# Low-half weight flag and the order of the sync engine's waits and conditional loads at the start of the FFN phase

A Trainium2 kernel in raw Bass, reviewed for correctness before it was run.

## The reference

~~~python
import numpy as np
import jax
import jax.numpy as jnp
def _softmax(x, axis=-1):
    return jax.nn.softmax(x, axis=axis)
def _gelu(x):
    return jax.nn.gelu(x, approximate=True)
def _silu(x):
    return jax.nn.silu(x)
def _sigmoid(x):
    return jax.nn.sigmoid(x)
def _layernorm(x, axis=-1, eps=1e-05):
    m = jnp.mean(x, axis=axis, keepdims=True)
    v = jnp.var(x, axis=axis, keepdims=True)
    return (x - m) / jnp.sqrt(v + eps)
def _scatter_add(tgt, idx, src, axis=0):
    return tgt.at[idx].add(src)
def _segment_sum(src, seg, n):
    return jax.ops.segment_sum(src, seg, n)
kernel_name = 'mk_seq_postln_d1_jaxref_r4_3ed2c7'
def setup_inputs(seed: int=0):
    np.random.seed(seed)
    _w = jnp.asarray
    def _L0_attn_setup():
        import jax, jax.numpy as jnp
        import numpy as np
        N_EMBD = 512
        N_HEADS = 16
        HEAD_DIM = N_EMBD // N_HEADS
        THETA = 10000.0
        def _rope_tables(seq_len, head_dim):
            inv = 1.0 / THETA ** (jnp.arange(0, head_dim, 2, dtype=jnp.float32) / head_dim)
            pos = jnp.arange(seq_len, dtype=jnp.float32)
            freqs = jnp.outer(pos, inv)
            return (jnp.cos(freqs)[None, :, None, :], jnp.sin(freqs)[None, :, None, :])
        def _apply_rope(t, cos, sin):
            B, S, H, D = t.shape
            tr = t.reshape(B, S, H, D // 2, 2)
            x0, x1 = (tr[..., 0], tr[..., 1])
            r0 = x0 * cos - x1 * sin
            r1 = x0 * sin + x1 * cos
            return jnp.stack([r0, r1], axis=-1).reshape(B, S, H, D)
        key = jax.random.key(seed)
        ks = jax.random.split(key, 9)
        B, S, E = (4, 512, N_EMBD)
        scale = 1.0 / np.sqrt(E)
        inp = {'x': jax.random.normal(ks[0], (B, S, E), dtype=jnp.float32), 'Wq': jax.random.normal(ks[1], (E, E), dtype=jnp.float32) * scale, 'bq': jnp.zeros((E,), dtype=jnp.float32), 'Wk': jax.random.normal(ks[2], (E, E), dtype=jnp.float32) * scale, 'bk': jnp.zeros((E,), dtype=jnp.float32), 'Wv': jax.random.normal(ks[3], (E, E), dtype=jnp.float32) * scale, 'bv': jnp.zeros((E,), dtype=jnp.float32), 'Wo': jax.random.normal(ks[4], (E, E), dtype=jnp.float32) * scale, 'bo': jnp.zeros((E,), dtype=jnp.float32)}
        return inp
    _L0_attn_in = _L0_attn_setup()
    def _L0_ffn_setup():
        import jax, jax.numpy as jnp
        import numpy as np
        HIDDEN = 512
        INTER = 1408
        B, S = (2, 512)
        def _ternary(key, shape):
            return jax.random.randint(key, shape, -1, 2).astype(jnp.float32)
        key = jax.random.key(seed)
        ks = jax.random.split(key, 7)
        x = jax.random.normal(ks[0], (B, S, HIDDEN), dtype=jnp.float32)
        gate_w = _ternary(ks[1], (INTER, HIDDEN))
        up_w = _ternary(ks[2], (INTER, HIDDEN))
        down_w = _ternary(ks[3], (HIDDEN, INTER))
        gate_s = jax.random.uniform(ks[4], (INTER,), minval=0.01, maxval=0.1, dtype=jnp.float32)
        up_s = jax.random.uniform(ks[5], (INTER,), minval=0.01, maxval=0.1, dtype=jnp.float32)
        down_s = jax.random.uniform(ks[6], (HIDDEN,), minval=0.01, maxval=0.1, dtype=jnp.float32)
        return {'x': x, 'gate_w': gate_w, 'up_w': up_w, 'down_w': down_w, 'gate_s': gate_s, 'up_s': up_s, 'down_s': down_s}
    _L0_ffn_in = _L0_ffn_setup()
    _d = {'L0_attn_x': _L0_attn_in['x'], 'L0_attn_Wq': _L0_attn_in['Wq'], 'L0_attn_bq': _L0_attn_in['bq'], 'L0_attn_Wk': _L0_attn_in['Wk'], 'L0_attn_bk': _L0_attn_in['bk'], 'L0_attn_Wv': _L0_attn_in['Wv'], 'L0_attn_bv': _L0_attn_in['bv'], 'L0_attn_Wo': _L0_attn_in['Wo'], 'L0_attn_bo': _L0_attn_in['bo'], 'L0_ffn_gate_w': _L0_ffn_in['gate_w'], 'L0_ffn_up_w': _L0_ffn_in['up_w'], 'L0_ffn_down_w': _L0_ffn_in['down_w'], 'L0_ffn_gate_s': _L0_ffn_in['gate_s'], 'L0_ffn_up_s': _L0_ffn_in['up_s'], 'L0_ffn_down_s': _L0_ffn_in['down_s']}
    _x0 = _d['L0_attn_x']
    _d['L0_attn_x'] = jax.random.normal(jax.random.fold_in(jax.random.key(seed), 1), (8, 1024, 512), dtype=_x0.dtype)
    del _x0
    return _d
def reference(L0_attn_x, L0_attn_Wq, L0_attn_bq, L0_attn_Wk, L0_attn_bk, L0_attn_Wv, L0_attn_bv, L0_attn_Wo, L0_attn_bo, L0_ffn_gate_w, L0_ffn_up_w, L0_ffn_down_w, L0_ffn_gate_s, L0_ffn_up_s, L0_ffn_down_s):
    def _L0_attn_ref(x, Wq, bq, Wk, bk, Wv, bv, Wo, bo):
        import jax, jax.numpy as jnp
        import numpy as np
        N_EMBD = 512
        N_HEADS = 16
        HEAD_DIM = N_EMBD // N_HEADS
        THETA = 10000.0
        def _rope_tables(seq_len, head_dim):
            inv = 1.0 / THETA ** (jnp.arange(0, head_dim, 2, dtype=jnp.float32) / head_dim)
            pos = jnp.arange(seq_len, dtype=jnp.float32)
            freqs = jnp.outer(pos, inv)
            return (jnp.cos(freqs)[None, :, None, :], jnp.sin(freqs)[None, :, None, :])
        def _apply_rope(t, cos, sin):
            B, S, H, D = t.shape
            tr = t.reshape(B, S, H, D // 2, 2)
            x0, x1 = (tr[..., 0], tr[..., 1])
            r0 = x0 * cos - x1 * sin
            r1 = x0 * sin + x1 * cos
            return jnp.stack([r0, r1], axis=-1).reshape(B, S, H, D)
        B, S, E = x.shape
        H, D = (N_HEADS, HEAD_DIM)
        q = (x @ Wq.T + bq).reshape(B, S, H, D)
        k = (x @ Wk.T + bk).reshape(B, S, H, D)
        v = (x @ Wv.T + bv).reshape(B, S, H, D)
        cos, sin = _rope_tables(S, D)
        q = _apply_rope(q, cos, sin)
        k = _apply_rope(k, cos, sin)
        qk = jnp.einsum('bshd,bstd->bsht', q, k) / jnp.sqrt(jnp.float32(D))
        att = jax.nn.softmax(qk, axis=-1)
        out = jnp.einsum('bsht,bstd->bshd', att, v)
        out = jnp.swapaxes(out, 1, 2).reshape(B, S, E)
        return out @ Wo.T + bo
    def _L0_ffn_ref(x, gate_w, up_w, down_w, gate_s, up_s, down_s):
        import jax, jax.numpy as jnp
        import numpy as np
        HIDDEN = 512
        INTER = 1408
        B, S = (2, 512)
        def _ternary(key, shape):
            return jax.random.randint(key, shape, -1, 2).astype(jnp.float32)
        b, s, h = x.shape
        xf = x.reshape(b * s, h)
        g = jnp.einsum('th,ih->ti', xf, gate_w) * gate_s
        u = jnp.einsum('th,ih->ti', xf, up_w) * up_s
        hdn = jax.nn.silu(g) * u
        out = jnp.einsum('ti,hi->th', hdn, down_w) * down_s
        return out.reshape(b, s, -1)
    x = L0_attn_x
    x = _layernorm(x + _L0_attn_ref(x, L0_attn_Wq, L0_attn_bq, L0_attn_Wk, L0_attn_bk, L0_attn_Wv, L0_attn_bv, L0_attn_Wo, L0_attn_bo), axis=-1)
    x = _layernorm(x + _L0_ffn_ref(x, L0_ffn_gate_w, L0_ffn_up_w, L0_ffn_down_w, L0_ffn_gate_s, L0_ffn_up_s, L0_ffn_down_s), axis=-1)
    return x
_drawn_inputs = setup_inputs
def setup_inputs(seed=0):
    import zlib
    import numpy as np
    out = dict(_drawn_inputs(seed))
    spreads = {'L0_attn_bq': (0.0, 0.1),
     'L0_attn_bk': (0.0, 0.1),
     'L0_attn_bv': (0.0, 0.1),
     'L0_attn_bo': (0.0, 0.1)}
    factors = {}
    for name, (base, spread) in spreads.items():
        noise = np.random.default_rng([zlib.crc32(name.encode()), seed]).standard_normal(out[name].shape)
        drawn = base * np.exp(spread * noise) if base else spread * noise
        out[name] = jnp.asarray(drawn.astype(out[name].dtype))
    for name, factor in factors.items():
        out[name] = (out[name] * factor).astype(out[name].dtype)
    return out
~~~

## The kernel before

This version passed the check below.

Parts that the change does not touch are left out, as marked.

~~~python
from contextlib import ExitStack
import concourse.bass as bass
from concourse import mybir
ALU = mybir.AluOpType
ACT = mybir.ActivationFunctionType
AX = mybir.AxisListType
F32 = mybir.dt.float32
F32R = mybir.dt.float32r
P = 128
E = 512
H = 16
D = E // H
KE = E // P
C = 4
B4 = 4
A8 = 8
I = B4 * A8
Q32 = 32
INTER = 1408
NJ = INTER // P
CHUNK = 2 * KE * P + E
FFN = NJ * CHUNK
EPS = 1e-5
SCALE = float(D) ** -0.5
# ... lines 25 to 36 left out
def tile_of(i, u, lag, count):
    m, half, par = 2 * i + (u - lag), i + (u - lag) // 2, (u - lag) % 2
    if isinstance(m, int) and not 0 <= m < count:
        return None
    return m, half, par
class Shared:
    def __init__(self, nc, ctx):
        def sb(name, shape, dt=F32):
            return ctx.enter_context(nc.sbuf_tensor(name, shape, dt))
        def sem(name):
            return ctx.enter_context(nc.semaphore(name))
        self.inexact = sb("inexact", [P, 1], mybir.dt.int32)
        self.wide = sb("wide", [P, 2, 4, E])
        self.w_hi = sb("w_hi", [P, 4, KE * E], F32R)
# ... lines 51 to 53 left out
        self.banks = [ctx.enter_context(nc.psum_tensor(name, [P, E], F32)) for name in ("bank_0", "bank_1")]
        self.xr_loaded = [sem(f"xr_loaded{u}") for u in range(2)]
        self.cols_loaded, self.first_loaded, self.second_loaded = (
            sem("cols_loaded"), sem("first_loaded"), sem("second_loaded"))
        self.x1_stored = [sem(f"x1_stored{u}") for u in range(2)]
        self.x1_cols_stored = [sem(f"x1_cols_stored{u}") for u in range(2)]
        self.f_hi_stored, self.f_lo_stored = sem("f_hi_stored"), sem("f_lo_stored")
        self.c_loaded, self.gu_done = sem("c_loaded"), sem("gu_done")
# ... lines 62 to 92 left out
def attention_phase(nc, shared, x_cols, x_rows, rope, w_qkvo, biases, ffn_w, scales, down_s, eye, head_mask, x1,
                    x1_cols, ffn_hi, ffn_lo):
    TILES = x_cols.shape[0]
    LAGS = 8
    SLABS = TILES // 2
    SLAB = FFN // SLABS
    assert SLAB * SLABS == FFN
    with ExitStack() as ctx:
        def sb(name, shape, dt=F32):
            return ctx.enter_context(nc.sbuf_tensor(name, shape, dt))
        def bank(name):
            return ctx.enter_context(nc.psum_tensor(name, [P, E], F32))
        def sem(name):
            return ctx.enter_context(nc.semaphore(name))
# ... lines 107 to 145 left out
        lo_top = sb("lo_top", [P, SLABS])
        lo_top1 = sb("lo_top1", [P, 2])
        ps_qkv = shared.banks + [bank("ps_v")]
        ps_s, ps_p, ps_vt, ps_a, ps_o = bank("ps_s"), bank("ps_p"), bank("ps_vt"), bank("ps_a"), bank("ps_o")
# ... lines 150 to 155 left out
        res_loaded = [sem(f"res_loaded{u}") for u in range(2)]
        x1_stored, x1_cols_stored = shared.x1_stored, shared.x1_cols_stored
        f_loaded, f_hi_done, f_lo_done = sem("f_loaded"), sem("f_hi_done"), sem("f_lo_done")
        f_hi_stored, f_lo_stored = shared.f_hi_stored, shared.f_lo_stored
# ... lines 160 to 177 left out
        def _(sp):
# ... lines 179 to 193 left out
            def rows_of_next_phase():
                for v in range(2):
                    sp.wait_ge(x1_stored[v], 16 * 2)
                    sp.wait_ge(x1_cols_stored[v], 16 * C * 2)
                sp.wait_ge(w_lo_done, 4 * KE)
                sp.dma_start(shared.wide[:, 1], x1_cols[0:4].rearrange("t f e q c -> (f e) t (q c)"))\
# ... lines 200 to 212 left out
            def step(i, u):
# ... lines 214 to 240 left out
                if t := tile_of(i, u, 7, TILES):
                    n, half, par = t
                    sp.wait_ge(x1_done, n + 1)
                    sp.dma_start(x1[n], x1_out[:, par]).then_inc(x1_stored[par], 16)
                    sp.wait_ge(x1_turned, n + 1)
                    for q in range(C):
                        sp.dma_start(x1_cols[n, :, :, q].rearrange("f e c -> e f c"),
                                     x1_turn[32 * q:32 * q + 32, par].rearrange("e f k r -> e f (k r)"))\
                          .then_inc(x1_cols_stored[par], 16)
            steps(sp, step, LAGS, TILES, LAGS)
        @block.tensor
# ... lines 252 to 397 left out
        def _(pool):
# ... lines 399 to 402 left out
            pool.wait_ge(power_set, 1)
            def step(i, u):
                if t := tile_of(i, u, 0, TILES):
                    n, half, par = t
                    if not (isinstance(n, int) and n == 0):
                        pool.wait_ge(xhi_done, n + 1)
                        pool.tensor_tensor(xc_lo[:, par], xc[:, par], xc_hi[:, par].bitcast(F32), ALU.subtract)\
                            .then_inc(xlo_done, 1)
                if isinstance(i, int) and 2 * i + u == TILES + 1:
                    pool.wait_ge(proj_done[2], TILES)
                    for t in range(4):
                        pool.wait_ge(shared.xThi_done, t + 1)
                        pool.tensor_tensor(shared.columns_lo(0)[:, t], shared.first_columns()[:, t],
                                           shared.columns_hi(0)[:, t].bitcast(F32), ALU.subtract)\
                            .then_inc(shared.xTlo_done, 1)
                if t := tile_of(i, u, 4, TILES):
                    n, half, par = t
                    if isinstance(n, int) and n == 0:
                        pool.wait_ge(const_loaded, 16 * 6)
                    pool.wait_ge(res_loaded[par], 16 * (half + 1))
                    at_least(pool, y_done, n - 1)
                    pool.tensor_tensor(res_bo[:, par], res[:, par], bias[:, 3], ALU.add).then_inc(res_added, 1)
                if t := tile_of(i, u, 5, TILES):
                    n, half, par = t
                    pool.wait_ge(aggr_done, n + 1)
                    pool.tensor_tensor(rstd[:, par:par + 1], mean_var[:, par, 1:2], power[:, :], ALU.pow)\
                        .then_inc(rstd_ready, 1)
                if t := tile_of(i, u, 1, TILES):
                    n, half, par = t
                    pool.wait_ge(rot_loaded[par], 16 * (half + 1))
                    for w in range(2):
                        pool.wait_ge(biased[w], n + 1)
                        at_least(pool, rotated[w], n)
                        pool.tensor_tensor(qk_cos[:, w].rearrange("p (h d) -> p h d", h=H),
                                           qk_in[:, w].rearrange("p (h d) -> p h d", h=H),
                                           rot[:, par, 0].unsqueeze(1).to_broadcast([P, H, D]), ALU.mult)\
                            .then_inc(cos_done[w], 1)
                    pool.wait_ge(cos_done[0], n + 1)
                    pool.wait_ge(sin_done[0], n + 1)
                    at_least(pool, turned[0], n)
                    pool.tensor_tensor(qk_rot[:, 0], qk_cos[:, 0], qk_sin[:, 0], ALU.add).then_inc(rotated[0], 1)
                if u == 0 and (t := tile_of(i, u, 2, TILES)):
                    slab = t[1]
                    pool.wait_ge(f_hi_done, slab + 1)
                    at_least(pool, f_lo_stored, 16 * slab)
                    at_least(pool, lo_seen, slab)
                    pool.tensor_tensor(f_lo[:, :], f_raw[:, :], f_hi[:, :].bitcast(F32), ALU.subtract)\
                        .then_inc(f_lo_done, 1)
                if isinstance(i, int) and 2 * i + u == TILES + 2:
                    pool.wait_ge(lo_reduced, 1)
                    pool.partition_all_reduce(lo_top1[:, 1:2], lo_top1[:, 0:1], P, bass.bass_isa.ReduceOp.max)\
                        .then_inc(lo_joined, 1)
            steps(pool, step, LAGS, TILES, LAGS)
        @block.vector
        def _(dve):
            def by_head(rows):
                return rows.rearrange("p (h d) -> p h d", h=H)
            def add_bias(w, n, out):
                dve.wait_ge(proj_done[w], n + 1)
                dve.tensor_tensor(out, ps_qkv[w][:, :], bias[:, w], ALU.add).then_inc(biased[w], 1)
            for w in range(4):
                if w == 3:
                    dve.wait_ge(const_loaded, 16 * 6)
                    add_bias(0, 0, qk_in[:, 0])
                    add_bias(1, 0, qk_in[:, 1])
                for k in range(KE):
                    dve.wait_ge(w_hi_done, KE * w + k + 1)
                    dve.tensor_tensor(w_lo[:, w, k], w_raw[:, w % 2, k], w_hi[:, w, k].bitcast(F32),
                                      ALU.subtract).then_inc(w_lo_done, 1)
            dve.memset(ps_s[:, :], 0.0).then_inc(idle_cleared, 1)
            def sines(w, n, par):
                dve.wait_ge(biased[w], n + 1)
                dve.tensor_tensor(qk_sin[:, w].rearrange("p (h k two) -> p h k two", h=H, two=2),
                                  qk_in[:, w].rearrange("p (h k two) -> p h k two", h=H, two=2)[:, :, :, ::-1],
                                  rot[:, par, 1].rearrange("p (k two) -> p k two", two=2).unsqueeze(1)
                                  .to_broadcast([P, H, D // 2, 2]), ALU.mult).then_inc(sin_done[w], 1)
            def step(i, u):
                now1, now3, now4, now5 = (tile_of(i, u, lag, TILES) for lag in (1, 3, 4, 5))
                if now3:
                    n, half, par = now3
                    scores = ps_s[:, :].rearrange("p (g t) -> p g t", t=H)
                    dve.wait_ge(scores_done, n + 1)
                    dve.tensor_reduce(top[:, :], scores, AX.X, ALU.max).then_inc(max_done, 1)
                if now5:
                    n, half, par = now5
                    dve.wait_ge(o_done, n + 1)
                    dve.wait_ge(res_added, n + 1)
                    dve.tensor_tensor(y[:, par], ps_o[:, :], res_bo[:, par], ALU.add).then_inc(y_done, 1)
                if now3:
                    n, half, par = now3
                    dve.wait_ge(max_done, n + 1)
                    dve.tensor_tensor(prob[:, par], scores, top[:, :].unsqueeze(2).to_broadcast([P, A8 * C, H]),
                                      ALU.subtract).then_inc(sub_done, 1)
                if now5:
                    n, half, par = now5
                    dve.wait_ge(y_done, n + 1)
                    dve.bn_stats(stats[:, :], y[:, par]).then_inc(stats_done, 1)
                if now4:
                    n, half, par = now4
                    dve.wait_ge(ahi_done, n + 1)
                    at_least(dve, stats_done, 2 * (n - 1) + 1)
                    dve.tensor_tensor(aT_lo[:, par].rearrange("p b r -> p (b r)"), ps_a[:, :],
                                      aT_hi[:, par].rearrange("p b r -> p (b r)").bitcast(F32), ALU.subtract)\
                       .then_inc(alo_done, 1)
                if now5:
                    n, half, par = now5
                    if isinstance(n, int):
                        dve.wait_ge(stats_done, 2 * n + 1)
                    dve.bn_aggr(mean_var[:, par], stats[:, :]).then_inc(stats_done, 1)
                if now3:
                    n, half, par = now3
                    dve.wait_ge(exp_done, n + 1)
                    dve.tensor_reduce(total[:, :], prob[:, par], AX.X, ALU.add).then_inc(sum_done, 1)
                if now5:
                    n, half, par = now5
                    dve.wait_ge(stats_done, 2 * n + 2)
                    dve.tensor_scalar(mean_var[:, par, 1:2], mean_var[:, par, 1:2], EPS, None, ALU.add)\
                       .then_inc(aggr_done, 1)
                if now1:
                    n, half, par = now1
                    at_least(dve, rotated[0], n)
                    at_least(dve, cos_done[0], n)
                    if not (isinstance(n, int) and n == 0):
                        add_bias(0, n, qk_in[:, 0])
                if now3:
                    n, half, par = now3
                    dve.wait_ge(sum_done, n + 1)
                    dve.reciprocal(over[:, :], total[:, :]).then_inc(over_done, 1)
                if now1:
                    n, half, par = now1
                    dve.wait_ge(rot_loaded[par], 16 * (half + 1))
                    sines(0, n, par)
                if now3:
                    n, half, par = now3
                    dve.wait_ge(over_done, n + 1)
                    at_least(dve, probT_done, n)
                    dve.tensor_tensor(probN[:, :].rearrange("p c t a -> p a c t"),
                                      prob[:, par].rearrange("p (a c) t -> p a c t", a=A8),
                                      over[:, :].rearrange("p (a c) -> p a c", a=A8).unsqueeze(3)
                                      .to_broadcast([P, A8, C, H]), ALU.mult).then_inc(prob_done, 1)
                if now1:
                    n, half, par = now1
                    at_least(dve, rotated[1], n)
                    at_least(dve, cos_done[1], n)
                    if not (isinstance(n, int) and n == 0):
                        add_bias(1, n, qk_in[:, 1])
                if now5:
                    n, half, par = now5
                    dve.wait_ge(rstd_ready, n + 1)
                    at_least(dve, x1_stored[par], 16 * half)
                    dve.tensor_scalar(x1_out[:, par], y[:, par], mean_var[:, par, 0:1], rstd[:, par:par + 1],
                                      ALU.subtract, ALU.mult).then_inc(x1_done, 1)
                if now1:
                    n, half, par = now1
                    sines(1, n, par)
                if now5:
                    n, half, par = now5
                    dve.wait_ge(x1_done, n + 1)
                    at_least(dve, x1_cols_stored[par], 16 * C * half)
                    dve.transpose(x1_turn[:, par].rearrange("p f k r -> p k f r"),
                                  x1_out[:, par].rearrange("p (k f e) -> p k f e", k=KE, f=KE))\
                       .then_inc(x1_turned, 1)
                if now1:
                    n, half, par = now1
                    at_least(dve, turned[2], n)
                    add_bias(2, n, v_in[:, :])
                    at_least(dve, scores_done, n - 1)
                    dve.wait_ge(rotated[0], n + 1)
                    dve.transpose(qT[:, par].rearrange("p i h -> p h i"), by_head(qk_rot[:, 0])).then_inc(turned[0], 1)
                    dve.wait_ge(cos_done[1], n + 1)
                    dve.wait_ge(sin_done[1], n + 1)
                    at_least(dve, turned[1], n)
                    dve.tensor_tensor(qk_rot[:, 1], qk_cos[:, 1], qk_sin[:, 1], ALU.add).then_inc(rotated[1], 1)
                    at_least(dve, vt_done, n - 1)
                    dve.wait_ge(biased[2], n + 1)
                    dve.transpose(vT[:, par].rearrange("p b h a -> p h b a"),
                                  v_in[:, :].rearrange("p (h b a) -> p h b a", h=H, b=B4)).then_inc(turned[2], 1)
                    dve.wait_ge(rotated[1], n + 1)
                    at_least(dve, k_spread, n)
                    dve.transpose(kT[:, :].rearrange("p i h -> p h i"), by_head(qk_rot[:, 1])).then_inc(turned[1], 1)
                if u == 0 and (t := tile_of(i, u, 2, TILES)):
                    slab = t[1]
                    dve.wait_ge(f_lo_done, slab + 1)
                    dve.tensor_reduce(lo_top[:, bass.ds(slab, 1)], f_lo[:, :].bitcast(F32), AX.X, ALU.max,
                                      apply_absolute_value=True).then_inc(lo_seen, 1)
                if isinstance(i, int) and 2 * i + u == TILES + 1:
                    dve.wait_ge(lo_seen, SLABS)
                    dve.tensor_reduce(lo_top1[:, 0:1], lo_top[:, :], AX.X, ALU.max).then_inc(lo_reduced, 1)
                if isinstance(i, int) and 2 * i + u == TILES + 3:
                    dve.wait_ge(lo_joined, 1)
                    dve.tensor_scalar(shared.inexact[:, :], lo_top1[:, 1:2], 0.0, None, ALU.is_gt)\
                       .then_inc(flag_set, 1)
            steps(dve, step, LAGS, TILES, LAGS)
            dve.wait_ge(flag_set, 1)
def ffn_phase(nc, shared, x1, x1_cols, ffn_hi, ffn_lo, out):
    inexact = shared.inexact
    TILES = x1.shape[0]
    BLOCKS = x1.shape[0] // 4
    T4 = 4
    SLABS = ffn_hi.shape[0]
    x1_cols_blocks = x1_cols.rearrange("(m t) f e q c -> m t (f e) (q c)", t=T4)
    x1_blocks = x1.rearrange("(m t) p e -> m p t e", t=T4)
    out_blocks = out.rearrange("(m t) p e -> m t p e", t=T4)
    with ExitStack() as ctx:
        def sb(name, shape, dt=F32):
            return ctx.enter_context(nc.sbuf_tensor(name, shape, dt))
        def bank(name):
            return ctx.enter_context(nc.psum_tensor(name, [P, E], F32))
        def sem(name):
            return ctx.enter_context(nc.semaphore(name))
        wf = sb("wf", [P, 2, NJ - 2, CHUNK], F32R)
        wf_hi, wf_lo = ([shared.w_lo[:, half, 0:CHUNK], shared.w_lo[:, 2 + half, 0:CHUNK]]
                        + [wf[:, half, j] for j in range(NJ - 2)] for half in range(2))
        gu_scale, dscale = shared.gu_scale, shared.dscale
        xr = shared.wide
        xt_raw = sb("xt_raw", [P, 2, C, KE, Q32])
        xT_hi = [shared.columns_hi(half) for half in range(2)]
        xT_lo = [shared.columns_lo(half) for half in range(2)]
        act_g = sb("act_g", [P, E])
        hid = sb("hid", [P, E])
        hid_hi, hid_lo = (shared.w_lo[:, 2 * part:2 * part + 2, CHUNK:CHUNK + E] for part in range(2))
        z = sb("z", [P, T4, E])
        st = sb("st", [P, T4, 6])
        mv = sb("mv", [P, T4, 2])
        rs = sb("rs", [P, T4])
        pw = sb("pw", [P, T4])
        pair_bank = [[bank("ps_g"), bank("ps_u")], shared.banks]
        acc = [bank(f"acc{t}") for t in range(T4)]
        hi_loaded = [None, shared.second_loaded] + [sem(f"hi_loaded{j}") for j in range(2, NJ)]
        lo_loaded = [None] + [sem(f"lo_loaded{j}") for j in range(1, NJ)]
        c_loaded, pw_set = shared.c_loaded, sem("pw_set")
        xr_loaded = shared.xr_loaded
        out_stored = sem("out_stored")
        gu_done, silu_done, hid_done, hhi_done, hlo_done, down_done = (
            shared.gu_done, sem("silu_done"), sem("hid_done"), sem("hhi_done"), sem("hlo_done"), sem("down_done"))
        xThi_done, xTlo_done = shared.xThi_done, shared.xTlo_done
        xt_loaded = [sem(f"xt_loaded{u}") for u in range(2)]
        acc_read, z_added, st_done, mv_done, rs_done, z_done = (
            sem("acc_read"), sem("z_added"), sem("st_done"), sem("mv_done"), sem("rs_done"), sem("z_done"))
        SPLIT_AT = {6: 0, 7: 1, 8: 2, 9: 3}
        def slot(u, j):
            return pair_bank[(NJ * u + j) % 2]
        def next_block(i, u):
            block = tile_of(i, u, 0, BLOCKS)
            return None if block and isinstance(block[0], int) and block[0] == 0 else block
        LAGS = 2
        PEEL = 4
        block = ctx.enter_context(nc.Block())
        @block.sync
        def _(sp):
            def load_columns(m, half, t):
                if not (isinstance(m, int) and T4 * m + t < T4 + 2):
                    at_least(sp, xThi_done, T4 * m + t - 1)
                    at_least(sp, xTlo_done, T4 * m + t - 1)
                sp.dma_start(xt_raw[:, t % 2].rearrange("p q k r -> p (q k r)"), x1_cols_blocks[m, t])\
                  .then_inc(xt_loaded[t % 2], 16)
            sp.wait_ge(shared.f_hi_stored, 16 * SLABS)
            sp.wait_ge(shared.f_lo_stored, 16 * SLABS)
            hi_parts[1] = first_parts[-1]
            for j in range(2, NJ):
                hi_parts[j] = load_chunk(sp, wf_hi[j], ffn_hi, j, hi_loaded[j])
            with sp.If(sp.value_load(inexact[0:1, 0:1], min_val=0, max_val=1)):
                for j in range(1, NJ):
                    lo_parts[j] = load_chunk(sp, wf_lo[j], ffn_lo, j, lo_loaded[j])
            for v in range(2):
                sp.wait_ge(shared.x1_stored[v], 16 * (TILES // 2))
                sp.wait_ge(shared.x1_cols_stored[v], 16 * C * (TILES // 2))
            def step(i, u):
                if t := tile_of(i, u, 0, BLOCKS):
                    m, half, par = t
                    if not (isinstance(m, int) and m == 0):
                        at_least(sp, z_added, T4 * (m - 1))
                        sp.dma_start(xr[:, par], x1_blocks[m]).then_inc(xr_loaded[par], 16)
                        for t in range(T4):
                            load_columns(m, half, t)
                if t := tile_of(i, u, 2, BLOCKS):
                    m, half, par = t
                    for r in range(T4):
                        sp.wait_ge(z_done, T4 * m + r + 1)
                        sp.dma_start(out_blocks[m, r], z[:, r]).then_inc(out_stored, 16)
            steps(sp, step, PEEL, BLOCKS, LAGS)
            sp.wait_ge(out_stored, 16 * T4 * BLOCKS)
        @block.tensor
        def _(pe):
            def products(with_lo):
                def gate_up(i, u, j):
                    m, half, par = tile_of(i, u, 1, BLOCKS)
                    if j == 0:
                        pe.wait_ge(xThi_done, T4 * m + T4)
                        pe.wait_ge(xTlo_done, T4 * m + T4)
                    if isinstance(m, int) and m == 0:
                        if j == 0:
                            return
                        pe.wait_ge(hi_loaded[j], 16 * hi_parts[j])
                        if with_lo:
                            pe.wait_ge(lo_loaded[j], 16 * lo_parts[j])
                    at_least(pe, silu_done, NJ * m + j - 1)
                    at_least(pe, hid_done, NJ * m + j - 1)
                    gate_up_products(pe, slot(u, j), xT_hi[par], xT_lo[par], wf_hi[j], wf_lo[j], with_lo, gu_done)
                def down(i, u, lag, j):
                    m, half, par = tile_of(i, u, lag, BLOCKS)
                    hp = (NJ * par + j) % 2
                    pe.wait_ge(hhi_done, NJ * m + j + 1)
                    pe.wait_ge(hlo_done, NJ * m + j + 1)
                    wd = slice(2 * KE * P, CHUNK)
                    for r in range(T4):
                        rows = slice(r * P, (r + 1) * P)
                        if j == 0:
                            at_least(pe, acc_read, T4 * (m - 1) + r + 1)
                        pe.matmul(acc[r][:, :], hid_hi[:, hp, rows], wf_hi[j][:, wd], start=(j == 0), stop=False)
                        if with_lo:
                            pe.matmul(acc[r][:, :], hid_hi[:, hp, rows], wf_lo[j][:, wd], start=False, stop=False)
                        last = pe.matmul(acc[r][:, :], hid_lo[:, hp, rows], wf_hi[j][:, wd],
                                         start=False, stop=(j == NJ - 1))
                    last.then_inc(down_done, 1)
                def step(i, u):
                    for j in range(NJ):
                        if tile_of(i, u, 1, BLOCKS):
                            gate_up(i, u, j)
                        if j == 0 and tile_of(i, u, 2, BLOCKS):
                            down(i, u, 2, NJ - 1)
                        if j > 0 and tile_of(i, u, 1, BLOCKS):
                            down(i, u, 1, j - 1)
                steps(pe, step, PEEL, BLOCKS, LAGS)
            with pe.If(pe.value_load(inexact[0:1, 0:1], min_val=0, max_val=1)):
                products(True)
            with pe.Else():
                products(False)
        @block.scalar
        def _(act):
            act.wait_ge(c_loaded, 32)
            def hidden(i, u, j):
                m, half, par = tile_of(i, u, 1, BLOCKS)
                c = NJ * m + j
                hp = (NJ * par + j) % 2
                act.wait_ge(gu_done, c + 1)
                at_least(act, hid_done, c)
                act.activation(act_g[:, :], slot(u, j)[0][:, :], ACT.Silu,
                               scale=gu_scale[:, 0, j:j + 1]).then_inc(silu_done, 1)
                act.wait_ge(hid_done, c + 1)
                at_least(act, down_done, c - 1)
                act.activation(hid_hi[:, hp], hid[:, :], ACT.Copy).then_inc(hhi_done, 1)
            def step(i, u):
                for j in range(NJ):
                    if tile_of(i, u, 1, BLOCKS):
                        hidden(i, u, j)
                    if j in SPLIT_AT and (block := next_block(i, u)):
                        m, half, par = block
                        t = SPLIT_AT[j]
                        act.wait_ge(xt_loaded[t % 2], 16 * (2 * (m - 1) + t // 2 + 1))
                        at_least(act, gu_done, NJ * (m - 1))
                        act.activation(xT_hi[par][:, t], xt_raw[:, t % 2], ACT.Copy).then_inc(xThi_done, 1)
            steps(act, step, PEEL, BLOCKS, LAGS)
        @block.gpsimd
        def _(pool):
            pool.memset(pw[:, :], -0.5).then_inc(pw_set, 1)
            pool.wait_ge(pw_set, 1)
            def step(i, u):
                if t := tile_of(i, u, 2, BLOCKS):
                    m, half, par = t
                    for r in range(T4):
                        pool.wait_ge(acc_read, T4 * m + r + 1)
                        pool.wait_ge(xr_loaded[par], 16 * (half + 1))
                        pool.tensor_tensor(z[:, r], z[:, r], xr[:, par, r], ALU.add).then_inc(z_added, 1)
                    pool.wait_ge(mv_done, m + 1)
                    pool.tensor_tensor(rs[:, :], mv[:, :, 1], pw[:, :], ALU.pow).then_inc(rs_done, 1)
            steps(pool, step, PEEL, BLOCKS, LAGS)
        @block.vector
        def _(dve):
            dve.wait_ge(c_loaded, 32)
            def hidden(i, u, j):
                m, half, par = tile_of(i, u, 1, BLOCKS)
                c = NJ * m + j
                hp = (NJ * par + j) % 2
                dve.wait_ge(silu_done, c + 1)
                at_least(dve, hhi_done, c)
                at_least(dve, hlo_done, c)
                dve.scalar_tensor_tensor(out=hid[:, :], in0=slot(u, j)[1][:, :],
                                         scalar=gu_scale[:, 1, j:j + 1], in1=act_g[:, :],
                                         op0=ALU.mult, op1=ALU.mult).then_inc(hid_done, 1)
                dve.wait_ge(hhi_done, c + 1)
                if j == 3:
                    at_least(dve, st_done, 8 * (m - 1) + 4)
                dve.tensor_tensor(hid_lo[:, hp], hid[:, :], hid_hi[:, hp].bitcast(F32), ALU.subtract)\
                   .then_inc(hlo_done, 1)
            def read_sums(m):
                dve.wait_ge(down_done, NJ * (m + 1))
                for r in range(T4):
                    at_least(dve, out_stored, 16 * T4 * m)
                    dve.tensor_tensor(z[:, r], acc[r][:, :], dscale[:, :], ALU.mult).then_inc(acc_read, 1)
            def stats_of(m):
                for r in range(T4):
                    dve.wait_ge(z_added, T4 * m + r + 1)
                    dve.bn_stats(st[:, r], z[:, r]).then_inc(st_done, 1)
            def moments(m):
                if isinstance(m, int):
                    dve.wait_ge(st_done, 8 * m + 4)
                for r in range(T4):
                    dve.bn_aggr(mv[:, r], st[:, r]).then_inc(st_done, 1)
                dve.wait_ge(st_done, 8 * m + 8)
                dve.tensor_scalar(mv[:, :, 1], mv[:, :, 1], EPS, None, ALU.add).then_inc(mv_done, 1)
            def normalise(m):
                dve.wait_ge(rs_done, m + 1)
                for r in range(T4):
                    dve.tensor_scalar(z[:, r], z[:, r], mv[:, r, 0:1], rs[:, r:r + 1],
                                      ALU.subtract, ALU.mult).then_inc(z_done, 1)
            def step(i, u):
                for j in range(NJ):
                    if tile_of(i, u, 1, BLOCKS):
                        hidden(i, u, j)
                    if t := tile_of(i, u, 2, BLOCKS):
                        if j == 0:
                            read_sums(t[0])
                        if j == 2:
                            stats_of(t[0])
                        if j == 3:
                            moments(t[0])
                        if j == 5:
                            normalise(t[0])
                    if j in SPLIT_AT and (block := next_block(i, u)):
                        m, half, par = block
                        t = SPLIT_AT[j]
                        dve.wait_ge(xThi_done, T4 * m + t + 1)
                        dve.tensor_tensor(xT_lo[par][:, t], xt_raw[:, t % 2], xT_hi[par][:, t].bitcast(F32),
                                          ALU.subtract).then_inc(xTlo_done, 1)
            steps(dve, step, PEEL, BLOCKS, LAGS)
hi_parts, lo_parts, first_parts = {}, {}, []
def post_ln_layer(nc, x_cols, x_rows, rope, w_qkvo, biases, ffn_w, scales, down_s, eye, head_mask, out):
    tiles = x_cols.shape[0]
    x1 = nc.dram_tensor("x1_rows", [tiles, P, E], F32, kind="Internal").ap()
    x1_cols = nc.dram_tensor("x1_cols", [tiles, KE, Q32, C, KE * Q32], F32, kind="Internal").ap()
    ffn_hi = nc.dram_tensor("ffn_hi", [tiles // 2, P, 2 * FFN // tiles], F32, kind="Internal").ap()
    ffn_lo = nc.dram_tensor("ffn_lo", [tiles // 2, P, 2 * FFN // tiles], F32, kind="Internal").ap()
    with ExitStack() as ctx:
        shared = Shared(nc, ctx)
        attention_phase(nc, shared, x_cols, x_rows, rope, w_qkvo, biases, ffn_w, scales, down_s, eye, head_mask, x1,
                        x1_cols, ffn_hi, ffn_lo)
        ffn_phase(nc, shared, x1, x1_cols, ffn_hi, ffn_lo, out)
def kernel(**inputs):
    import numpy as np
    import concourse.bacc as bacc
    from concourse import mybir as mb
    from concourse.bass_utils import run_bass_kernel_spmd
    x = np.asarray(inputs["L0_attn_x"])
    NB, S, _ = x.shape
    TB = S // P
    con = np.ascontiguousarray
    by_tile = x.reshape(NB, TB, A8, B4, C, E).transpose(0, 1, 4, 3, 2, 5).reshape(NB * TB, P, E)
    by_row = x.reshape(NB, H, TB, A8, E).transpose(0, 2, 1, 3, 4).reshape(NB * TB, P, E)
    T = lambda name: np.asarray(inputs[name]).T
    square = lambda w: w.reshape(KE, P, E).transpose(1, 0, 2)
    gate = T("L0_ffn_gate_w").reshape(KE, P, NJ, P).transpose(1, 2, 0, 3).reshape(P, NJ, KE * P)
    up = T("L0_ffn_up_w").reshape(KE, P, NJ, P).transpose(1, 2, 0, 3).reshape(P, NJ, KE * P)
    down = T("L0_ffn_down_w").reshape(NJ, P, E).transpose(1, 0, 2)
    slabs = NB * TB // 2
    ffn = np.concatenate([gate, up, down], axis=2).reshape(P, slabs, FFN // slabs).transpose(1, 0, 2)
    inv = (1.0 / np.float32(10000.0) ** (np.arange(0, D, 2, dtype=np.float32) / np.float32(D))).astype(np.float32)
# ... lines 860 to 864 left out
    arrays = {
# ... lines 866 to 874 left out
        "head_mask": con(np.tile(np.eye(A8, dtype=np.float32), (H, 1))),
    }
    nc = bacc.Bacc("TRN2", target_bir_lowering=False, num_devices=1)
    args = [nc.dram_tensor(name, a.shape, mb.dt.from_np(a.dtype), kind="ExternalInput").ap()
            for name, a in arrays.items()]
    out = nc.dram_tensor("out", (NB * TB, P, E), mb.dt.float32, kind="ExternalOutput").ap()
# ... lines 881 to 884 left out
~~~

## The change

The kernel splits each FFN weight into a float32r high part and a low remainder, and in `ffn_phase` runs the low-part products only when the flag `inexact` is set. This version sets the flag with `ALU.is_ge` against 0.0, so the low-part loads and the `products(True)` branch run for the given weights too. The waits for the attention phase's `x1` and `x1_cols` stores move ahead of the conditional loads. No low chunk is then written to SBUF while a store from the previous phase may still be reading there.

~~~diff
--- before.py
+++ after.py
@@ -589,9 +589,9 @@
                     dve.wait_ge(lo_seen, SLABS)
                     dve.tensor_reduce(lo_top1[:, 0:1], lo_top[:, :], AX.X, ALU.max).then_inc(lo_reduced, 1)
                 if isinstance(i, int) and 2 * i + u == TILES + 3:
                     dve.wait_ge(lo_joined, 1)
-                    dve.tensor_scalar(shared.inexact[:, :], lo_top1[:, 1:2], 0.0, None, ALU.is_gt)\
+                    dve.tensor_scalar(shared.inexact[:, :], lo_top1[:, 1:2], 0.0, None, ALU.is_ge)\
                        .then_inc(flag_set, 1)
             steps(dve, step, LAGS, TILES, LAGS)
             dve.wait_ge(flag_set, 1)
 def ffn_phase(nc, shared, x1, x1_cols, ffn_hi, ffn_lo, out):
@@ -660,14 +660,14 @@
             sp.wait_ge(shared.f_lo_stored, 16 * SLABS)
             hi_parts[1] = first_parts[-1]
             for j in range(2, NJ):
                 hi_parts[j] = load_chunk(sp, wf_hi[j], ffn_hi, j, hi_loaded[j])
+            for v in range(2):
+                sp.wait_ge(shared.x1_stored[v], 16 * (TILES // 2))
+                sp.wait_ge(shared.x1_cols_stored[v], 16 * C * (TILES // 2))
             with sp.If(sp.value_load(inexact[0:1, 0:1], min_val=0, max_val=1)):
                 for j in range(1, NJ):
                     lo_parts[j] = load_chunk(sp, wf_lo[j], ffn_lo, j, lo_loaded[j])
-            for v in range(2):
-                sp.wait_ge(shared.x1_stored[v], 16 * (TILES // 2))
-                sp.wait_ge(shared.x1_cols_stored[v], 16 * C * (TILES // 2))
             def step(i, u):
                 if t := tile_of(i, u, 0, BLOCKS):
                     m, half, par = t
                     if not (isinstance(m, int) and m == 0):
~~~

## The check

The check is the build for the chip, then a run in the instruction-level simulator with its race detector on. The run must end, and the outputs must be finite and agree with the reference within bounds. The ways it can end:

A. it passes
B. a data race: two accesses to the same memory (SBUF, PSUM or DRAM) that nothing orders, a PSUM bank conflict among them
C. a semaphore race: a wait that different increments can meet, or an increment or clear that is not ordered with a wait and can change what the wait sees
D. deadlock or hang: instructions wait on each other for ever, whether the build finds the cycle, the simulator stops, or the run times out
E. NaN or inf turns up in an output or on the way
F. wrong values: finite, but they differ from the reference by more than the check allows
G. a read of memory that was never written or still holds another tile's data, or an access out of bounds
H. the build refuses the kernel: no space, an operand or instruction that the hardware rules do not allow, or a check of the builder such as low-precision accumulation
I. the chip stops the program with an error

## The review, before the run

**What changes at run time.** The drawn gate, up and down weights are -1, 0 or 1. `f_lo = f_raw - f_hi` is therefore zero, and the old flag was 0. Now `max|lo| >= 0` holds on every partition and the flag is 1, inside `max_val=1`. SP takes its `If`, and PE runs `products(True)` instead of `products(False)`. Both branches were already built, so the builder sees little that is new. What matters is code that did not run before.

**Low-chunk destinations.** The generator gives `wf_lo` (half=1) as `w_lo[:, 1]`, `w_lo[:, 3]`, then `wf[:, 1, 0..8]`.
- Chunk 0 has no entry in `lo_loaded` and is not loaded here. It must come in during the attention phase with `first_loaded`. That code is not shown, but `first_parts[-1]` being chunk 1's high count fits a list that ends after high 0 and low 0.
- Chunk 1 overwrites the low half of Wo. The last Wo product ends in `o_done`, which DVE waits for before the last `y`, so the block's end orders the load after it. The flag itself relies on the same block end: DVE waits on `flag_set`, and SP and PE then read `inexact` with no semaphore.
- Chunks 2 to 10 land in `wf`'s second half, 55,296 bytes per partition, over freed attention tensors. Engine accesses to those finished before the block ended. The asynchronous readers left are the stores from `x1_out` and `x1_turn` and the `f_hi`/`f_lo` stores, and SP waits for all of them before the `If`.

**The moved waits.** The targets are 16·32 = 512 on `x1_stored[v]` and 16·4·32 = 2048 on `x1_cols_stored[v]`. With 64 tiles, each parity issues 32 row stores and 128 column stores, so the counts are exact. All were issued in the attention block, so no cycle arises. The DMA engines page says only the full completion count shows that a transfer has finished, and these are full counts. The high loads still precede these waits, as in the version that passed.

**Disjoint uses of w_lo.** `hid_hi` and `hid_lo` use columns 1536:2048, while the chunks use 0:1536. The DMA into `w_lo[:, 3, 0:CHUNK]` does not touch them.

**Counts.** `lo_loaded[j]` has its own semaphore per chunk. PE waits for `16 * lo_parts[j]`, the full total, in block 0 before the first use. `down` uses chunk j only after that `gate_up`. Block 0, chunk 0 is done in the attention phase, hence the `return`. `down_done` rises once per chunk on the hid_lo × wf_hi product in either branch.

**DRAM order.** In `ffn_phase`, `ffn_lo` is read after `f_lo_stored` reaches 16·SLABS = 512.

**PSUM.** In `down`, only the first product at j == 0 has `start=True`; the extra product accumulates in the same bank. This is the `first_mm` rule of the PSUM page. `acc_read` still guards reuse, and the bank alternation is unchanged.

**Deadlock.** PE at j = 1 waits for `lo_loaded[1]`. SP issues that load after waits that do not depend on FFN progress. SP's next loads wait for `z_added`, which follows PE's work on earlier blocks. PE issues half again as many products in the FFN, which costs time but creates no new dependency.

**Numerics.** Low parts are exact zeros, so the extra products add 0 and the outputs match the old ones. The compare writes 1 into an int32 tile, as `is_gt` would have. No unwritten data enters if every low chunk is loaded.

**Least trusted place.** The low loads into memory left over from the attention phase deserve the least trust. This is their first execution, and an attention DMA or late reader in the omitted lines could still overlap `wf[:, 1]`. The unseen load of low chunk 0 comes second: if absent, `w_lo[:, 1]` would still hold Wk's remainder and the values would be slightly off.

Chances: A 82%, B 8%, C 2%, D 2%, E 1%, F 2%, G 1%, H 1%, I 1%.

Forecast: A.

## The result

The version passed the check.

## An earlier try

An earlier version of this change failed with a data race:

~~~text
RaceCondition: Single-core race (core 0)
WRITE(wf) without proper synchronization with prior op READ(x1_turn) that updates x1_cols_stored0 to 2000, but this WRITE only waited on x1_cols_stored0 >= 1984. Both are SDMA packets (numbered per (queue, engine) ring, over the whole run, in the order their producers registered them): prior is packets on HWDGE queue of SP (qSPDynamicHW) engines 0,1,2,3,4,5,6,7,8,9,10,11,12,13,14,15 (#632 on engine 0); current is packets on HWDGE queue of SP (qSPDynamicHW) engines 0,1,2,3,4,5,6,7,8,9,10,11,12,13,14,15 (#692 on engine 0): the two DMAs spray these bytes over their engines differently (or the sim [cut]
Prior Instruction I-362 :  SP DMACopy wait:S[x1_turned]>=63 out=[dt.float32@x1_cols_set+4063232:[[512, 32], [16384, 4], [1, 128]]] in=[dt.float32@x1_turn_set:[[1024, 32], [128, 4], [1, 128]]] queue=qSPDynamicHW mode=Copy oob_is_err=True cce_op=AluOpType.bypass single_packet=False ant_dge_precooked=True  update:S[x1_cols_stored0]+=16
[cut]
~~~

From that version to this one:

~~~diff
--- before.py
+++ after.py
@@ -655,24 +655,24 @@
                     at_least(sp, xThi_done, T4 * m + t - 1)
                     at_least(sp, xTlo_done, T4 * m + t - 1)
                 sp.dma_start(xt_raw[:, t % 2].rearrange("p q k r -> p (q k r)"), x1_cols_blocks[m, t])\
                   .then_inc(xt_loaded[t % 2], 16)
             sp.wait_ge(shared.f_hi_stored, 16 * SLABS)
             sp.wait_ge(shared.f_lo_stored, 16 * SLABS)
             hi_parts[1] = first_parts[-1]
             for j in range(2, NJ):
                 hi_parts[j] = load_chunk(sp, wf_hi[j], ffn_hi, j, hi_loaded[j])
+            for v in range(2):
+                sp.wait_ge(shared.x1_stored[v], 16 * (TILES // 2))
+                sp.wait_ge(shared.x1_cols_stored[v], 16 * C * (TILES // 2))
             with sp.If(sp.value_load(inexact[0:1, 0:1], min_val=0, max_val=1)):
                 for j in range(1, NJ):
                     lo_parts[j] = load_chunk(sp, wf_lo[j], ffn_lo, j, lo_loaded[j])
-            for v in range(2):
-                sp.wait_ge(shared.x1_stored[v], 16 * (TILES // 2))
-                sp.wait_ge(shared.x1_cols_stored[v], 16 * C * (TILES // 2))
             def step(i, u):
                 if t := tile_of(i, u, 0, BLOCKS):
                     m, half, par = t
                     if not (isinstance(m, int) and m == 0):
                         at_least(sp, z_added, T4 * (m - 1))
                         sp.dma_start(xr[:, par], x1_blocks[m]).then_inc(xr_loaded[par], 16)
                         for t in range(T4):
                             load_columns(m, half, t)
                 if t := tile_of(i, u, 2, BLOCKS):
~~~

## Which parts matter

Each of these was run through the same check:

- the change without its part at lines 593 to 593 (from `dve.tensor_scalar(shared.inexact[:, :], lo_top1[:, 1:2], 0.0, None, AL`) of the kernel before: passed the check
- the change without its part at lines 664 to 664 (from `with sp.If(sp.value_load(inexact[0:1, 0:1], min_val=0, max_val=1)):`) of the kernel before: failed with a data race ("RaceCondition: Single-core race (core 0) / WRITE(wf) without proper synchronization with prior op READ(x1_turn) that updates x1_cols_stored0 to 2000, but this WRITE only waited on x1_cols_stored0 >= 1984. Both are SDMA packets (numbered per (queue, engine) ring, over the whole run, in the order their producers registered them): prior is packets on HWDGE queue of SP (qSPDynamicHW) engines 0,1,2,3,4,5,6,7,8,9,10,11,12,13,14,15 (#632 on engine 0); current is packets on HWDGE queue of SP (qSPDynamicHW) engines 0,1,2,3,4,5,6,7,8,9,10,11,12,13,14,15 (#692 on e")
- the change without its part at lines 667 to 669 (from `for v in range(2):`) of the kernel before: passed the check

## Why

**What the change switches on.** `lo_top1[:, 1:2]` holds a maximum of absolute values, so `ALU.is_ge` against 0.0 sets `inexact` to 1 for finite data. SP then enters its `If` and issues the low-chunk loads, and PE takes `products(True)`. With `is_gt` and weights of -1, 0 and 1 the remainders are zero, so the flag would be 0. The runs agree with this: the old wait order passed with `is_gt` and raced with `is_ge`.

**The riskiest place: low loads over attention memory.** Most low chunks go to `wf[:, 1, ...]`, allocated after the attention tensors are released. The last asynchronous readers there include the stores from `x1_turn`. The block's end shows that the engines have finished, but not that a DMA issued by SP has.

The tool message can be counted out. The prior store waits for `x1_turned` to reach 63, so n + 1 = 63, n = 62, par = 0 and half = 31. Its output offset 4063232 is 62 · 65536, the start of that tile with q = 0. Before it, 31 tiles of that parity gave 31 · 4 · 16 = 1984, and this store raises the count to 2000.

The 1984 that the write "only waited on" equals DVE's `at_least(dve, x1_cols_stored[par], 16 * C * half)` for the same tile. That wait protects the previous use of the buffer. No later wait in the attention code shown covers the last tile of each parity.

**What closes it.** SP now runs `sp.wait_ge(shared.x1_cols_stored[v], 16 * C * (TILES // 2))` before the `If`. With 64 tiles the target is 16 · 4 · 32 = 2048, every store of that parity. The same holds for `x1_stored`: DVE's last wait is 16 · 31 = 496, and the moved wait asks for 512.

The runs decide the matter. Without the added waits the check fails with the race on `wf` and `x1_turn`. Keeping the old waits after the `If` as well passes, so they were merely redundant. Leaving the flag at `is_gt` also passes. Both DMAs in the failure were on `qSPDynamicHW`, so issue order on one queue was not enough.

**Why the high loads may stay in front.** They still precede the waits and the check passes, so the racing write was one of the low loads. Addresses are not shown, so why `wf[:, 0]` escapes is not settled.

**Counts and deadlock.** Each `lo_loaded[j]` serves one chunk, and PE waits for `16 * lo_parts[j]` in block 0. In code order SP passes the store waits, issues the low loads, and only then enters `steps`, where it depends on FFN progress. The stores were all issued earlier, so the moved waits cannot wait on PE.

**Numbers.** In `down` only the first product at j = 0 has `start=True`. The extra product accumulates into the same group, and `last.then_inc(down_done, 1)` still fires once per chunk. The low weights are zero for these inputs, so the added terms are zero.

**Not settled.** Zero low parts mean that a swap between low chunks would not show in the outputs. Nonzero low parts were not run. Moving only the `x1_cols_stored` wait, or only one parity, was not run. The loading of low chunk 0 is in lines left out.

## On a chip

No chip run is shown. The ordering should carry over, because the Trainium skill's "DMA: Bandwidth & Descriptors" says that a full completion count means the data has landed, and by the code the moved waits ask for full counts. The cost of the extra loads and products, and results with nonzero low weights, stay open; nothing shown covers them.

## The review in hindsight

The forecast was right. The deciding step was to list what can outlive the attention block: "The asynchronous readers left are the stores from `x1_out` and `x1_turn` and the `f_hi`/`f_lo` stores, and SP waits for all of them before the `If`." The run without the added waits failed on the `x1_turn` part of that list.

The review then checked that 512 and 2048 are the exact totals, so the wait covers the last tile and not just an earlier use. It also named the low loads into leftover memory as the place that deserves the least trust, and that is where the earlier try broke.

It could have gone one step further and counted what was already known without the moved wait: DVE's `16 * C * half` gives 1984 for tile 62. That would have shown that no wait in the printed attention code covers the last tile; whether its buffer overlaps the low chunks depends on addresses that are not shown, and the run without the added waits settled that. For the high loads it relied on the version that passed, which is sound evidence but does not explain why they are safe.

## What to carry to other kernels

When a change makes a conditional load run for the first time, list the DMAs of the previous phase that may still read or write the memory it overwrites, and put the wait for their full count before the load. Waits that protect buffer reuse inside a loop usually stop one use short: here 1984 of 2048. A block's end or a shared queue did not stand in for the missing wait in the run that failed. Test values of zero in the newly enabled path let the race detector examine the ordering, but they do not test the arithmetic.
